# A change to a kernel

A Trainium2 kernel in Tile. Each change is traced through the code before it is run; then its result is given, and at the end why.

## The inputs

From the reference program:

~~~python
kernel_name = 'mk_gps_d4_gnn_r8_c858e6'
~~~

The reference program's inputs, by name, type and shape:

~~~text
x: float32 [1250, 512]
src: int32 [21250]
dst: int32 [21250]
edge_attr_2: float32 [21250, 2]
edge_weight: float32 [21250]
L0_gnn_Wl: float32 [3, 512, 512]
L0_gnn_bl: float32 [3, 512]
L0_gnn_Wr: float32 [3, 512, 512]
L0_gnn_br: float32 [3, 512]
L0_gnn_We: float32 [3, 2, 512]
L0_gnn_att: float32 [3, 512]
L0_gnn_b_out: float32 [3, 512]
L0_gnn_gamma: float32 [3, 512]
L0_gnn_beta: float32 [3, 512]
L0_mix_W_qkv: float32 [512, 1536]
L0_mix_W_out: float32 [512, 512]
L0_mix_b_out: float32 [512]
L0_ffn_gate_w: float32 [1, 512, 8]
L0_ffn_experts: float32 [8, 512, 512]
L1_gnn_W1: float32 [512, 1024]
L1_gnn_att_src1: float32 [4, 256]
L1_gnn_att_dst1: float32 [4, 256]
L1_gnn_b1: float32 [1024]
L1_gnn_W2: float32 [1024, 1024]
L1_gnn_att_src2: float32 [4, 256]
L1_gnn_att_dst2: float32 [4, 256]
L1_gnn_b2: float32 [1024]
L1_gnn_fcW: float32 [1024, 512]
L1_gnn_fcb: float32 [512]
L1_mix_Wq: float32 [512, 512]
L1_mix_Wk: float32 [512, 512]
L1_mix_Wv: float32 [512, 512]
L1_mix_W1: float32 [512, 512]
L1_mix_W2: float32 [512, 512]
L1_ffn_gate_w: float32 [8, 512]
L1_ffn_gate_b: float32 [8]
L1_ffn_sw1: float32 [2, 256, 512]
L1_ffn_sb1: float32 [2, 256]
L1_ffn_sw2: float32 [2, 512, 256]
L1_ffn_sb2: float32 [2, 512]
L1_ffn_rw1: float32 [8, 256, 512]
L1_ffn_rb1: float32 [8, 256]
L1_ffn_rw2: float32 [8, 512, 256]
L1_ffn_rb2: float32 [8, 512]
L2_gnn_W_bases: float32 [512, 256]
L2_gnn_W_comb: float32 [512, 32]
L2_gnn_b_comb: float32 [32]
L2_gnn_conv_bias: float32 [512]
L2_gnn_W_res: float32 [512, 512]
L2_gnn_b_res: float32 [512]
L2_gnn_gamma: float32 [512]
L2_gnn_beta: float32 [512]
L2_mix_W_qkv: float32 [1536, 512]
L2_mix_W_out: float32 [512, 512]
L2_mix_b_out: float32 [512]
L2_ffn_rc_w1: float32 [512, 512, 3]
L2_ffn_rc_b1: float32 [512]
L2_ffn_rc_w2: float32 [10, 512, 3]
L2_ffn_rc_b2: float32 [10]
L2_ffn_sh_w1: float32 [256, 512, 9]
L2_ffn_sh_b1: float32 [256]
L2_ffn_sh_w2: float32 [512, 256, 1]
L2_ffn_sh_b2: float32 [512]
L2_ffn_e_w1: float32 [10, 512, 256]
L2_ffn_e_b1: float32 [10, 256]
L2_ffn_e_w2: float32 [10, 256, 512]
L2_ffn_e_b2: float32 [10, 512]
L2_ffn_ln_g: float32 [512]
L2_ffn_ln_b: float32 [512]
L3_gnn_W: float32 [512, 512]
L3_gnn_b: float32 [512]
L3_mix_w_qkv: float32 [1536, 512]
L3_mix_w_out: float32 [512, 512]
L3_mix_b_out: float32 [512]
L3_ffn_Wg: float32 [512, 32]
L3_ffn_W1: float32 [32, 512, 512]
L3_ffn_b1: float32 [32, 512]
L3_ffn_W2: float32 [32, 512, 512]
L3_ffn_b2: float32 [32, 512]
~~~

## The kernel

This version passes the check below. Parts that the changes do not touch are left out, as marked.

~~~python
from contextlib import ExitStack
import numpy as np
import concourse.bacc as bacc
import concourse.bass as bass
import concourse.tile as tile
from concourse import mybir
from concourse.bass_utils import run_bass_kernel_spmd
F32 = mybir.dt.float32
BF16 = mybir.dt.bfloat16
F16 = mybir.dt.float16
I32 = mybir.dt.int32
U32 = mybir.dt.uint32
U16 = mybir.dt.uint16
# ... lines 14 to 17 left out
D = 512
NT = 10
NP = NT * 128
# ... lines 21 to 25 left out
BIG = 1.0e30
SLICES = ((0, 512), (512, 512), (1024, 256))
CSL = ((0, 417), (417, 417), (834, 416))
CAP = 98
def rows(t):
    return LAST if t == NT - 1 else 128
class Net:
    def __init__(self, ctx, tc, I):
        self.tc, self.nc, self.I = tc, tc.nc, I
        nc = self.nc
        self.const = ctx.enter_context(tc.tile_pool(name="const", bufs=1))
        self.dram = ctx.enter_context(
            tc.tile_pool(name="dram", bufs=1, space=bass.MemoryType.DRAM))
        self.wp = ctx.enter_context(tc.tile_pool(name="weights", bufs=4))
        self.bp = ctx.enter_context(tc.tile_pool(name="biases", bufs=5))
        self.ps = ctx.enter_context(
            tc.tile_pool(name="psum", bufs=4, space=bass.MemoryType.PSUM))
        self.sm = ctx.enter_context(tc.tile_pool(name="small", bufs=2))
# ... lines 44 to 61 left out
        nc.vector.tensor_scalar(self.tri, ji, pi, None, op0=ALU.is_gt)
# ... lines 63 to 69 left out
    def mm(self, shape=(128, 512), dt=F32):
        return self.ps.tile(list(shape), dt, tag="mm", name="mm")
    def tp(self, shape, dt=F32):
        return self.ps.tile(list(shape), dt, tag="tp", name="tp")
    def evac(self, out, psum):
        self._evac ^= 1
        if self._evac:
            self.nc.scalar.copy(out, psum)
        else:
            self.nc.vector.tensor_copy(out, psum)
    def weight(self, src, k, n):
        w = self.wp.tile([128, k, n], F32, tag="w", name="w")
        self.nc.sync.dma_start(w, src.rearrange("(k p) n -> p k n", p=128))
        return w
    def rowvec(self, src, n=D):
        b = self.bp.tile([128, n], F32, tag="b", name="b")
        self.nc.sync.dma_start(b, src.unsqueeze(0).to_broadcast([128, n]))
        return b
# ... lines 88 to 91 left out
    def transpose_tile(self, dst, src, n=4):
        p = self.tp([128, n, 128])
        for c in range(n):
            self.nc.tensor.transpose(p[:, c, :], src[:, c * 128:(c + 1) * 128], self.ident)
        self.evac(dst, p)
    def transpose_all(self, dst, src):
        for t in range(NT):
            self.transpose_tile(dst[:, :, t * 128:(t + 1) * 128], src[:, t, :])
    def nat(self, xT, w, t, k=4, n0=0, n=512):
        p = self.mm([128, n])
        for c in range(k):
            self.nc.tensor.matmul(p, lhsT=xT[:, c, t * 128:(t + 1) * 128],
                                  rhs=w[:, c, n0:n0 + n], start=c == 0, stop=c == k - 1)
        return p
    def feat(self, w, xT, f, s, n, k=4):
        p = self.mm([128, n])
        for c in range(k):
            self.nc.tensor.matmul(p, lhsT=w[:, c, f * 128:(f + 1) * 128],
                                  rhs=xT[:, c, s:s + n], start=c == 0, stop=c == k - 1)
        return p
    def add_to_x(self, t, src):
        r = rows(t)
        self.nc.vector.tensor_tensor(self.x[:r, t, :], self.x[:r, t, :], src[:r], op=ALU.add)
    def stats(self, src, n=NT, eps=1e-5):
# ... lines 116 to 124 left out
        nc.vector.reciprocal(rs, rs)
        return mv, rs
    def layernorm(self, xn, xnT=None):
        mv, rs = self.stats(self.x)
        for t in range(NT):
            self.nc.vector.tensor_scalar(xn[:, t, :], self.x[:, t, :], mv[:, t, 0:1],
                                         rs[:, t:t + 1], op0=ALU.subtract, op1=ALU.mult)
            if xnT is not None:
                self.transpose_tile(xnT[:, :, t * 128:(t + 1) * 128], xn[:, t, :])
# ... lines 134 to 144 left out
    def bcast_T(self, dst, col):
        p = self.tp([128, 128])
        self.nc.tensor.transpose(p, col.to_broadcast([128, 128]), self.ident)
        self.evac(dst, p)
    def sort_edges(self):
# ... lines 150 to 156 left out
        tab = self.dram.tile([128 * T, 8], F32, name="edge_table")
        rowtab = self.dram.tile([128 * EC, 1], I32, name="row_table")
        with self.tc.tile_pool(name="sort", bufs=1) as p:
# ... lines 160 to 207 left out
            nc.vector.tensor_tensor(start, end, nt, op=ALU.subtract)
# ... lines 209 to 261 left out
    def count_edges(self, NB):
        nc = self.nc
        self.ctab = self.dram.tile([NP, NP + 4], F32, name="ctab")
        with self.tc.tile_pool(name="count", bufs=3) as p, \
                self.tc.tile_pool(name="count1", bufs=1) as p1:
            wide = p1.tile([128, NP], F16, name="wide")
# ... lines 268 to 282 left out
            for t in range(T):
# ... lines 284 to 287 left out
                for s, n in SLICES:
                    m = self.mm([128, n])
# ... lines 290 to 296 left out
                nc.scalar.activation(NB[:, t, :], q, AF.Copy, bias=-BIG, scale=BIG)
# ... lines 298 to 308 left out
            cm = p1.tile([128, NT], F32, name="cm")
            nc.vector.tensor_scalar(cm, s4[:, :, 2], 1.0, None, op0=ALU.max)
            nc.vector.reciprocal(cm, cm)
            mean = p1.tile([128, NT, 2], F32, name="mean")
            nc.vector.tensor_tensor(mean, s4[:, :, 0:2],
                                    cm.unsqueeze(2).to_broadcast([128, NT, 2]), op=ALU.mult)
            mtab = self.dram.tile([128 * T, 2], F32, name="mtab")
            mrec = p1.tile([128, T, 2], F32, name="mrec")
# ... lines 317 to 321 left out
            mrec2 = p1.tile([128, T, 2], F32, name="mrec2")
            nc.sync.dma_start(mrec2, mtab.rearrange("(p t) r -> p t r", t=T))
            nc.vector.tensor_tensor(self.rec[:, :, 3:5], self.rec[:, :, 3:5], mrec2, op=ALU.add)
    def linear_attention(self, xT, w_qkv, w_out, b_out, qscale, finish):
        nc = self.nc
        def phi(out, psum, n, scale):
            m = tmp.tile([128, 512], F32, tag="m", name="m")
            r = tmp.tile([128, 512], F32, tag="r", name="r")
            if scale == 1.0:
                nc.vector.tensor_scalar(m[:, :n], psum, 0.0, None, op0=ALU.min)
            else:
                nc.vector.tensor_scalar(m[:, :n], psum, scale, 0.0, op0=ALU.mult, op1=ALU.min)
            nc.scalar.activation(r[:, :n], psum, AF.Relu, scale=scale)
            nc.scalar.activation(m[:, :n], m[:, :n], AF.Exp)
            nc.vector.tensor_tensor(out, m[:, :n], r[:, :n], op=ALU.add)
        with self.tc.tile_pool(name="la", bufs=1) as p, \
                self.tc.tile_pool(name="latmp", bufs=2) as tmp:
            wk = self.weight(w_qkv[:, D:2 * D], 4, D)
            wv = self.weight(w_qkv[:, 2 * D:3 * D], 4, D)
            wq = self.weight(w_qkv[:, 0:D], 4, D)
# ... lines 342 to 344 left out
            for t in range(NT):
                phi(k[:, t, :], self.nat(xT, wk, t), D, 1.0)
                self.evac(v[:, t, :], self.nat(xT, wv, t))
            for f in range(4):
                for s, n in SLICES:
                    phi(q[:, f, s:s + n], self.feat(wq, xT, f, s, n), n, qscale)
            wo = self.weight(w_out, 4, D)
            bo = self.rowvec(b_out)
            kv = p.tile([128, 4, 128], F32, name="kv")
            ks = p.tile([128, 4, 128], F32, name="ks")
            for f in range(4):
                fs = slice(f * 128, (f + 1) * 128)
                a = self.mm([128, 128])
# ... lines 358 to 361 left out
                b = self.mm([128, 128])
# ... lines 363 to 368 left out
            for f in range(4):
                for s, n in SLICES:
                    num = self.mm([128, n])
                    nc.tensor.matmul(num, lhsT=kv[:, f, :], rhs=q[:, f, s:s + n],
                                     start=True, stop=True)
                    dps = self.mm([128, n])
# ... lines 375 to 377 left out
                    finish(den[:, :n], dps)
                    nc.vector.reciprocal(den[:, :n], den[:, :n])
                    nc.vector.tensor_tensor(q[:, f, s:s + n], num, den[:, :n], op=ALU.mult)
            for t in range(NT):
                o = tmp.tile([128, D], F32, tag="r", name="o")
                nc.vector.tensor_tensor(o, self.nat(q, wo, t), bo, op=ALU.add)
                self.add_to_x(t, o)
    def gatv2(self, k, cur, curT, NB, last):
        nc, I = self.nc, self.I
        tl = self.dram.tile([NP, D], F32, name="xl%d" % k)
        tr = self.dram.tile([NP, D], F32, name="xr%d" % k)
        H = self.dram.tile([NP, D + 1], F32, name="h%d" % k)
        wl = self.weight(I["L0_gnn_Wl"][k], 4, D)
        bl = self.rowvec(I["L0_gnn_bl"][k])
        wr = self.weight(I["L0_gnn_Wr"][k], 4, D)
        br = self.rowvec(I["L0_gnn_br"][k])
        att = self.rowvec(I["L0_gnn_att"][k])
        reset = self.reset
        with self.tc.tile_pool(name="gat", bufs=3) as p:
            we = self.bp.tile([128, D], F32, tag="b", name="we")[:2, :]
            nc.sync.dma_start(we, I["L0_gnn_We"][k])
            for t in range(NT):
                for w, b, dst in ((wl, bl, tl), (wr, br, tr)):
                    o = p.tile([128, D], F32, tag="s", name="o")
                    nc.vector.tensor_tensor(o, self.nat(curT, w, t), b, op=ALU.add)
                    nc.scalar.dma_start(dst[t * 128:(t + 1) * 128, :], o)
            mprev = p.tile([128, 1], F32, tag="m", name="m")
            nc.vector.memset(mprev, -BIG)
# ... lines 406 to 419 left out
            def right(t):
                xl, xr, ea = st[t]
                m = self.mm()
# ... lines 423 to 425 left out
            def logits(t):
# ... lines 427 to 431 left out
                junk = p.tile([128, D], F32, tag="s", name="junk")
                nc.vector.scalar_tensor_tensor(junk, s, 1.0, att, op0=ALU.mult, op1=ALU.mult,
                                               accum_out=lg)
                st[t] = [xl, lg]
            def spread(t):
                xl, lg = st[t]
                lr = self.tp([128, 128])
                nc.tensor.transpose(lr, lg.to_broadcast([128, 128]), self.ident)
                st[t] = [xl, lr]
            def weights(t):
# ... lines 442 to 446 left out
                nc.vector.tensor_tensor_reduce(out=z, in0=lr, in1=NB[:, t, :], op0=ALU.add,
                                               op1=ALU.max, scale=1.0, scalar=m0, accum_out=m1)
                neg = p.tile([128, 1], F32, tag="neg", name="neg")
                nc.vector.tensor_scalar(neg, m1, -1.0, None, op0=ALU.mult)
                w = p.tile([128, 128], F32, tag="w", name="w")
                den = p.tile([128, 1], F32, tag="den", name="den", bufs=5)
                nc.scalar.activation(w, z, AF.Exp, bias=neg, accum_out=den)
                sc = p.tile([128, 1], F32, tag="sc", name="sc", bufs=5)
                nc.scalar.activation(sc, m0, AF.Exp, bias=neg)
# ... lines 456 to 464 left out
            def mix(t):
                xl, wT, den, sc = st[t]
                y = self.mm()
# ... lines 468 to 479 left out
            stages = ((mix, 7), (turn, 6), (spread, 5), (right, 3), (weights, 5), (logits, 4),
# ... lines 481 to 485 left out
        with self.tc.tile_pool(name="gato", bufs=2) as p:
            b = self.rowvec(I["L0_gnn_b_out"][k])
            ga = self.rowvec(I["L0_gnn_gamma"][k])
            be = self.rowvec(I["L0_gnn_beta"][k])
            for t in range(NT):
# ... lines 491 to 494 left out
                nc.vector.reciprocal(r, r)
# ... lines 496 to 499 left out
            for t in range(NT):
                if last:
                    self.add_to_x(t, cur[:, t, :])
                else:
                    self.transpose_tile(curT[:, :, t * 128:(t + 1) * 128], cur[:, t, :])
    def norm_relu(self, cur, gamma, beta):
        nc = self.nc
        mv, rs = self.stats(cur)
        for t in range(NT):
            c = cur[:, t, :]
            nc.vector.tensor_scalar(c, c, mv[:, t, 0:1], rs[:, t:t + 1],
                                    op0=ALU.subtract, op1=ALU.mult)
            nc.gpsimd.tensor_tensor(c, c, gamma, op=ALU.mult)
            nc.gpsimd.tensor_tensor(c, c, beta, op=ALU.add)
            nc.scalar.activation(c, c, AF.Relu)
    def layer0_attn(self):
        nc, I = self.nc, self.I
        with self.tc.tile_pool(name="l0", bufs=1) as p:
            xn = p.tile([128, NT, D], F32, name="xn")
            xnT = p.tile([128, 4, NP], F32, name="xnT")
            self.sort_edges()
            self.layernorm(xn, xnT)
            self.linear_attention(
                xnT, I["L0_mix_W_qkv"], I["L0_mix_W_out"], I["L0_mix_b_out"], 1.0,
                lambda o, d: nc.vector.tensor_scalar(o, d, 1e-6, None, op0=ALU.add))
            with self.tc.tile_pool(name="nb", bufs=1) as pb:
                NB = pb.tile([128, T, 128], BF16, name="NB")
                self.reset = pb.tile([128, T], F32, name="reset")
                nc.vector.tensor_scalar(self.reset, self.same, -1.0, 2.0 * BIG,
# ... lines 529 to 531 left out
                for k in range(3):
                    self.gatv2(k, xn, xnT, NB, k == 2)
# ... lines 534 to 540 left out
    def store_x(self, dst):
        nc = self.nc
        main = (NT - 1) * 128
        nc.sync.dma_start(dst[:main, :].rearrange("(t p) d -> p t d", p=128),
                          self.x[:, :NT - 1, :])
        nc.scalar.dma_start(dst[main:, :], self.x[:LAST, NT - 1, :])
    def layer0_ffn(self):
        nc, I = self.nc, self.I
        M = N // 8
        with self.tc.tile_pool(name="l0f", bufs=1) as p, \
                self.tc.tile_pool(name="l0ft", bufs=2) as tmp:
            xn = p.tile([128, NT, D], F32, name="xn")
            xnT = p.tile([128, 4, NP], F32, name="xnT")
            self.layernorm(xn, xnT)
# ... lines 555 to 558 left out
            for t in range(NT):
                r = rows(t)
                g = self.nat(xnT, gw, t, n=8)
                nc.vector.tensor_scalar(K[:r, t, :], g[:r], 1e-10, None, op0=ALU.max)
            for it in range(8):
# ... lines 564 to 568 left out
                nc.vector.reciprocal(cs, cs)
                nc.vector.tensor_tensor(K, K, cs.unsqueeze(1).to_broadcast([128, NT, 8]),
# ... lines 571 to 574 left out
                nc.vector.reciprocal(rs, rs)
                nc.vector.tensor_tensor(K, K, rs.unsqueeze(2).to_broadcast([128, NT, 8]),
                                        op=ALU.mult)
            KT = p.tile([8, NP], F32, name="KT")
            for t in range(NT):
                q = self.tp([8, 128])
                nc.tensor.transpose(q, K[:, t, :], self.ident)
                self.evac(KT[:, t * 128:(t + 1) * 128], q)
# ... lines 583 to 599 left out
            nc.vector.scalar_tensor_tensor(sel[:, 0, :N], KT[:, :N], 0.5, sel[:, 1, :N],
                                           op0=ALU.is_gt, op1=ALU.mult)
# ... lines 602 to 612 left out
            nc.vector.reciprocal(cnt, cnt)
            nc.vector.tensor_tensor(G, G, cnt.unsqueeze(2).to_broadcast([128, NT, 8]),
                                    op=ALU.mult)
            for e in range(8):
                w = self.weight(I["L0_ffn_experts"][e], 4, D)
                for t in range(NT):
                    self.add_scaled(t, self.nat(xnT, w, t), G[:, t, e:e + 1])
# ... lines 620 to 623 left out
    def global_attention(self, xn, xnT):
        nc, I = self.nc, self.I
        with self.tc.tile_pool(name="ga", bufs=3) as big, \
                self.tc.tile_pool(name="ga1", bufs=1) as p1, \
                self.tc.tile_pool(name="gatmp", bufs=3) as tmp:
            def large(shape):
                return big.tile(shape, F32, tag="big", name="big")
            wk = self.weight(I["L1_mix_WkT"], 4, D)
            kT = large([128, 4, NP])
            mx = p1.tile([128, 4], F32, name="mx")
            sm = p1.tile([128, 4], F32, name="sm")
            for f in range(4):
                for s, n in SLICES:
                    self.evac(kT[:, f, s:s + n], self.feat(wk, xnT, f, s, n))
                nc.vector.tensor_reduce(mx[:, f:f + 1], kT[:, f, :N], AX.X, ALU.max)
                nc.vector.tensor_scalar(mx[:, f:f + 1], mx[:, f:f + 1], -1.0, None, op0=ALU.mult)
                nc.scalar.activation(kT[:, f, :N], kT[:, f, :N], AF.Exp, bias=mx[:, f:f + 1],
                                     accum_out=sm[:, f:f + 1])
            nc.vector.reciprocal(sm, sm)
            ke = large([128, NT, D])
            for t in range(NT):
                q = self.tp([128, 4, 128])
                for f in range(4):
                    nc.tensor.transpose(q[:, f, :], kT[:, f, t * 128:(t + 1) * 128], self.ident)
                self.evac(ke[:, t, :].rearrange("p (f d) -> p f d", f=4), q)
            wv = self.weight(I["L1_mix_WvT"], 4, D)
            v = large([128, NT, D])
            for t in range(NT):
                self.evac(v[:, t, :], self.nat(xnT, wv, t))
            ctx = p1.tile([128, 4, D], F32, name="ctx")
            for f in range(4):
                c = self.mm()
                for t in range(NT):
                    r = rows(t)
                    nc.tensor.matmul(c, lhsT=ke[:r, t, f * 128:(f + 1) * 128], rhs=v[:r, t, :],
                                     start=t == 0, stop=t == NT - 1)
                nc.vector.tensor_scalar(ctx[:, f, :], c, sm[:, f:f + 1], None, op0=ALU.mult)
            wq = self.weight(I["L1_mix_WqT"], 4, D)
            qT = large([128, 4, NP])
            for t in range(NT):
                q = self.nat(xnT, wq, t)
                m = tmp.tile([128, 1], F32, tag="m", name="m")
                nc.vector.tensor_reduce(m, q, AX.X, ALU.max)
                nc.vector.tensor_scalar(m, m, -1.0, None, op0=ALU.mult)
                z = tmp.tile([128, 1], F32, tag="z", name="z")
                e = tmp.tile([128, D], F32, tag="e", name="e")
                nc.scalar.activation(e, q, AF.Exp, bias=m, accum_out=z)
                nc.vector.reciprocal(z, z)
                nc.vector.tensor_scalar(e, e, z, float(D) ** -0.5, op0=ALU.mult, op1=ALU.mult)
                self.transpose_tile(qT[:, :, t * 128:(t + 1) * 128], e)
            yT = large([128, 4, NP])
            for t in range(NT):
                a = self.nat(qT, ctx, t)
                nc.vector.tensor_tensor(xn[:, t, :], xn[:, t, :], a, op=ALU.add)
                self.transpose_tile(yT[:, :, t * 128:(t + 1) * 128], xn[:, t, :])
            w1 = self.weight(I["L1_mix_W1T"], 4, D)
            zT = large([128, 4, NP])
            for f in range(4):
                for s, n in SLICES:
                    self.evac(zT[:, f, s:s + n], self.feat(w1, yT, f, s, n))
            w2 = self.weight(I["L1_mix_W2T"], 4, D)
            for t in range(NT):
                r = rows(t)
                nc.gpsimd.tensor_tensor(self.x[:r, t, :], self.x[:r, t, :], xn[:r, t, :],
                                        op=ALU.add)
                self.add_to_x(t, self.nat(zT, w2, t))
    def attention_logits(self, xT, k, src, a_src, a_dst, a):
        nc, I = self.nc, self.I
        with self.tc.tile_pool(name="al", bufs=2) as p, \
                self.tc.tile_pool(name="al1", bufs=1) as p1:
            wa = p1.tile([128, k, 8], F32, name="wa")
            for h in range(4):
                w = self.weight(I[src][:, h * 256:(h + 1) * 256], k, 256)
                for i, name in enumerate((a_src, a_dst)):
                    att = self.rowvec(I[name][h], 256)
                    for c in range(k):
                        junk = p.tile([128, 256], F32, tag="junk", name="junk")
                        nc.vector.scalar_tensor_tensor(
                            junk, w[:, c, :], 1.0, att, op0=ALU.mult, op1=ALU.mult,
                            accum_out=wa[:, c, i * 4 + h:i * 4 + h + 1])
            for t in range(NT):
                self.evac(a[:, t, :], self.nat(xT, wa, t, k=k, n=8))
    def spread_rows(self, dst, cols):
        n = cols.shape[1]
        for i in range(0, n, 4):
            m = min(4, n - i)
            q = self.tp([128, m, 128])
            for j in range(m):
# ... lines 712 to 831 stand in the diff
        m8 = p.tile([128, 8], F32, tag="m8", name="m8")
        nc.vector.max(m8, v)
        i8 = p.tile([128, 8], U32, tag="i8", name="i8")
        nc.vector.max_index(i8, m8, v)
        f8 = p.tile([128, 8], F32, tag="f8", name="f8")
        nc.vector.tensor_copy(f8, i8)
        oh = []
        for j in range(2):
            o = p.tile([128, n], F32, tag="oh%d" % j, name="oh")
            nc.vector.tensor_scalar(o, self.iota[:, :n], f8[:, j:j + 1], None, op0=ALU.is_equal)
            oh.append(o)
        return m8, f8, oh
    def softmax(self, p, psum, n, bias=None):
        nc = self.nc
        e = p.tile([128, n], F32, tag="sme", name="sme")
        if bias is not None:
            nc.vector.tensor_tensor(e, psum, bias, op=ALU.add)
        else:
            nc.vector.tensor_copy(e, psum)
        m = p.tile([128, 1], F32, tag="smm", name="smm")
        nc.vector.tensor_reduce(m, e, AX.X, ALU.max)
        nc.vector.tensor_scalar(m, m, -1.0, None, op0=ALU.mult)
        z = p.tile([128, 1], F32, tag="smz", name="smz")
        nc.scalar.activation(e, e, AF.Exp, bias=m, accum_out=z)
        nc.vector.reciprocal(z, z)
        nc.vector.tensor_scalar(e, e, z, None, op0=ALU.mult)
        return e
    def layer1_ffn(self):
        nc, I = self.nc, self.I
        with self.tc.tile_pool(name="l1f", bufs=1) as p, \
                self.tc.tile_pool(name="l1ft", bufs=2) as tmp:
            xn = p.tile([128, NT, D], F32, name="xn")
            xnT = p.tile([128, 4, NP], F32, name="xnT")
            self.layernorm(xn, xnT)
            gw = p.tile([128, 4, 8], F32, name="gw")
            nc.sync.dma_start(gw, I["L1_ffn_gate_wT"].rearrange("(k p) n -> p k n", p=128))
            gb = self.rowvec(I["L1_ffn_gate_b"], 8)
            cw = p.tile([128, NT, 8], F32, name="cw")
            cwT = p.tile([10, NP], F32, name="cwT")
            nc.vector.memset(cwT, 1.0)
            b2 = p.tile([10, D], F32, name="b2")
            nc.sync.dma_start(b2[:8, :], I["L1_ffn_rb2"])
            nc.sync.dma_start(b2[8:10, :], I["L1_ffn_sb2"])
            for t in range(NT):
                pr = self.softmax(tmp, self.nat(xnT, gw, t, n=8), 8, gb)
                m8, f8, oh = self.top2(tmp, pr)
                nc.vector.tensor_scalar(cw[:, t, :], oh[0], m8[:, 0:1], None, op0=ALU.mult)
                nc.vector.scalar_tensor_tensor(cw[:, t, :], oh[1], m8[:, 1:2], cw[:, t, :],
                                               op0=ALU.mult, op1=ALU.add)
                q = self.tp([8, 128])
                nc.tensor.transpose(q, cw[:, t, :], self.ident)
                self.evac(cwT[:8, t * 128:(t + 1) * 128], q)
            def hidden(w1, b1):
                w = self.weight(w1, 4, 256)
                b = self.colvec(b1, 2)
                hT = tmp.tile([128, 2, NP], F32, tag="hT", name="hT", bufs=3)
                for f in range(2):
                    for s, n in SLICES:
                        nc.scalar.activation(hT[:, f, s:s + n], self.feat(w, xnT, f, s, n),
                                             AF.Gelu, bias=b[:, f:f + 1])
                return hT
            hs, ws = [], []
            for i in range(2):
                hs.append(hidden(I["L1_ffn_sw1T"][i], I["L1_ffn_sb1"][i]))
                ws.append(self.weight(I["L1_ffn_sw2T"][i], 2, D))
            for t in range(NT):
                ts = slice(t * 128, (t + 1) * 128)
                y = self.mm()
                for i in range(2):
                    for f in range(2):
                        nc.tensor.matmul(y, lhsT=hs[i][:, f, ts], rhs=ws[i][:, f, :],
                                         start=i + f == 0, stop=False)
                nc.tensor.matmul(y, lhsT=cwT[:, ts], rhs=b2, start=False, stop=True)
                self.add_to_x(t, y)
            for e in range(8):
                hT = hidden(I["L1_ffn_rw1T"][e], I["L1_ffn_rb1"][e])
                w = self.weight(I["L1_ffn_rw2T"][e], 2, D)
                for t in range(NT):
                    self.add_scaled(t, self.nat(hT, w, t, k=2), cw[:, t, e:e + 1])
    def layer2_attn(self):
        nc, I = self.nc, self.I
        with self.tc.tile_pool(name="l2", bufs=1) as p:
            xnT = p.tile([128, 4, NP], F32, name="xnT")
            with self.tc.tile_pool(name="l2n", bufs=1) as pn:
                xn = pn.tile([128, NT, D], F32, name="xn")
                self.layernorm(xn, xnT)
            self.linear_attention(
                xnT, I["L2_mix_W_qkvT"], I["L2_mix_W_outT"], I["L2_mix_b_out"], 1.0,
                lambda o, d: nc.vector.tensor_scalar(o, d, 1e-4, None, op0=ALU.max))
            with self.tc.tile_pool(name="egc", bufs=2) as tmp, \
                    self.tc.tile_pool(name="egc1", bufs=1) as p1:
                dinv = p1.tile([128, NT], F32, name="dinv")
# ... lines 924 to 926 left out
                nc.vector.reciprocal(dinv, dinv)
                wb = self.weight(I["L2_gnn_W_bases"], 4, 256)
                wc = self.weight(I["L2_gnn_W_comb"], 4, 32)
                wr = self.weight(I["L2_gnn_W_res"], 4, D)
                bc = self.rowvec(I["L2_gnn_b_comb"], 32)
                b1 = self.rowvec(I["L2_gnn_conv_bias"])
                b2 = self.rowvec(I["L2_gnn_b_res"])
                bases = p1.tile([128, NT, 256], F32, name="bases")
                comb = p1.tile([128, NT, 32], F32, name="comb")
                for t in range(NT):
                    nc.vector.tensor_scalar(bases[:, t, :], self.nat(xnT, wb, t, n=256),
                                            dinv[:, t:t + 1], None, op0=ALU.mult)
                    nc.vector.tensor_tensor(comb[:, t, :], self.nat(xnT, wc, t, n=32), bc,
                                            op=ALU.add)
                out = p1.tile([128, NT, D], F32, name="out")
                for t in range(NT):
                    o = out[:, t, :]
                    nc.vector.tensor_tensor(o, self.nat(xnT, wr, t), b1, op=ALU.add)
# ... lines 945 to 949 left out
                    y = self.mm([128, 256])
# ... lines 951 to 957 left out
                    for b in range(4):
                        m = tmp.tile([128, 8, 64], F32, tag="m", name="m")
                        nc.vector.tensor_tensor(
                            m, wt[:, :, b:b + 1].to_broadcast([128, 8, 64]),
                            ag[:, b:b + 1, :].to_broadcast([128, 8, 64]), op=ALU.mult)
                        nc.gpsimd.tensor_tensor(o, o, m.rearrange("p h f -> p (h f)"),
                                                op=ALU.add)
                self.norm_relu(out, self.rowvec(I["L2_gnn_gamma"]),
                               self.rowvec(I["L2_gnn_beta"]))
                for t in range(NT):
                    self.add_to_x(t, out[:, t, :])
    def layer2_ffn(self):
        nc, I = self.nc, self.I
        with self.tc.tile_pool(name="l2f", bufs=1) as p:
# ... lines 972 to 975 left out
            xT = xp[:, :, 4:4 + NP]
            self.layernorm(z, xT)
# ... lines 978 to 987 left out
            with self.tc.tile_pool(name="l2c", bufs=2) as cp, \
                    self.tc.tile_pool(name="l2c1", bufs=1) as cp1:
# ... lines 990 to 993 left out
                for f in range(4):
                    w = cp.tile([128, 12, 128], F32, tag="cw", name="cw")
                    nc.sync.dma_start(w, I["L2_ffn_rc_w1p"][f])
                    for s, n in CSL:
                        y = self.mm([128, n])
                        conv(y, w, xp, 3, 3, s, n)
                        nc.scalar.activation(rc[:, f, 1 + s:1 + s + n], y, AF.Gelu,
                                             bias=b1[:, f:f + 1])
# ... lines 1002 to 1004 left out
                nc.sync.dma_start(rb2, I["L2_ffn_rc_b2"].unsqueeze(1))
                for s, n in CSL:
                    y = self.mm([10, n])
# ... lines 1008 to 1010 left out
                for f in range(2):
                    w = cp.tile([128, 36, 128], F32, tag="cw", name="cw")
                    nc.sync.dma_start(w, I["L2_ffn_sh_w1p"][f])
                    for s, n in CSL:
                        y = self.mm([128, n])
                        conv(y, w, xp, 9, 0, s, n)
                        nc.scalar.activation(sh[:, f, s:s + n], y, AF.Silu, bias=sb1[:, f:f + 1])
# ... lines 1018 to 1022 left out
            nc.sync.dma_start(b2[10:11, :], I["L2_ffn_sh_b2"].unsqueeze(0))
            ws = self.weight(I["L2_ffn_sh_w2T"], 2, D)
            with self.tc.tile_pool(name="l2ft", bufs=2) as tmp:
                for t in range(NT):
# ... lines 1027 to 1032 left out
                    neg = tmp.tile([128, 1], F32, tag="neg", name="neg")
                    nc.vector.tensor_scalar(neg, m8[:, 0:1], -1.0, None, op0=ALU.mult)
                    ev = tmp.tile([128, 2], F32, tag="ev", name="ev")
                    tot = tmp.tile([128, 1], F32, tag="tot", name="tot")
                    nc.scalar.activation(ev, m8[:, 0:2], AF.Exp, bias=neg, accum_out=tot)
                    nc.vector.reciprocal(tot, tot)
# ... lines 1039 to 1045 left out
                    self.evac(gT[:10, ts], q)
                    y = self.mm()
# ... lines 1048 to 1052 left out
                for e in range(10):
                    w1 = self.weight(I["L2_ffn_e_w1"][e], 4, 256)
                    b1 = self.colvec(I["L2_ffn_e_b1"][e], 2)
                    w2 = self.weight(I["L2_ffn_e_w2"][e], 2, D)
                    hT = tmp.tile([128, 2, NP], F32, tag="hT", name="hT")
                    for f in range(2):
                        for s, n in SLICES:
                            y = self.feat(w1, xT, f, s, n)
# ... lines 1061 to 1064 left out
                            nc.scalar.activation(r[:, :n], y, AF.Relu, bias=b1[:, f:f + 1])
                            nc.scalar.activation(m[:, :n], m[:, :n], AF.Exp)
                            nc.vector.scalar_tensor_tensor(hT[:, f, s:s + n], m[:, :n], -1.0,
                                                           r[:, :n], op0=ALU.add, op1=ALU.add)
                    for t in range(NT):
                        nc.vector.scalar_tensor_tensor(z[:, t, :], self.nat(hT, w2, t, k=2),
                                                       gates[:, t, e:e + 1], z[:, t, :],
                                                       op0=ALU.mult, op1=ALU.add)
                ga = self.rowvec(I["L2_ffn_ln_g"])
                be = self.rowvec(I["L2_ffn_ln_b"])
                mv, rs = self.stats(z)
                for t in range(NT):
                    c = z[:, t, :]
                    nc.vector.tensor_scalar(c, c, mv[:, t, 0:1], rs[:, t:t + 1],
                                            op0=ALU.subtract, op1=ALU.mult)
                    nc.gpsimd.tensor_tensor(c, c, ga, op=ALU.mult)
                    nc.gpsimd.tensor_tensor(c, c, be, op=ALU.add)
                    self.add_to_x(t, c)
    def layer3_attn(self):
        nc, I = self.nc, self.I
        with self.tc.tile_pool(name="l3", bufs=1) as p:
            xnT = p.tile([128, 4, NP], F32, name="xnT")
            with self.tc.tile_pool(name="l3n", bufs=1) as pn:
                xn = pn.tile([128, NT, D], F32, name="xn")
                self.layernorm(xn, xnT)
            th = self.dram.tile([NP, D], F32, name="gcn_h")
            H = self.dram.tile([NP, D], F32, name="gcn_sum")
            with self.tc.tile_pool(name="gcn", bufs=3) as tmp:
                deg = self.s4[:, :, 3]
                pos = p.tile([128, NT], F32, name="pos")
                nc.vector.tensor_scalar(pos, deg, 0.0, None, op0=ALU.is_gt)
# ... lines 1096 to 1099 left out
                nc.vector.reciprocal(dinv, dinv)
                nc.vector.tensor_tensor(dinv, dinv, pos, op=ALU.mult)
                w = self.weight(I["L3_gnn_W"], 4, D)
                for t in range(NT):
                    o = tmp.tile([128, D], F32, tag="o", name="o")
                    nc.vector.tensor_scalar(o, self.nat(xnT, w, t), dinv[:, t:t + 1], None,
# ... lines 1106 to 1109 left out
                for t in range(T):
# ... lines 1111 to 1115 left out
                    y = self.mm()
# ... lines 1117 to 1122 left out
            self.linear_attention(
                xnT, I["L3_mix_w_qkvT"], I["L3_mix_w_outT"], I["L3_mix_b_out"], 0.125,
                lambda o, d: nc.vector.tensor_scalar(o, d, 1e-8, None, op0=ALU.add))
            with self.tc.tile_pool(name="gcno", bufs=3) as tmp:
                b = self.rowvec(I["L3_gnn_b"])
                for t in range(NT):
# ... lines 1129 to 1132 left out
                    self.add_to_x(t, h)
    def layer3_ffn(self):
        nc, I = self.nc, self.I
        NE, ROWS = 32, 32 * CAP
        buf = self.dram.tile([ROWS, D], F32, name="moe_in")
        obuf = self.dram.tile([ROWS, D], F32, name="moe_out")
        with self.tc.tile_pool(name="l3f", bufs=1) as p, \
                self.tc.tile_pool(name="l3ft", bufs=3) as tmp:
# ... lines 1141 to 1145 left out
            xn = p.tile([128, NT, D], F32, name="xn")
# ... lines 1147 to 1149 left out
            with self.tc.tile_pool(name="l3r", bufs=1) as pr:
                xnT = pr.tile([128, 4, NP], F32, name="xnT")
                self.layernorm(xn, xnT)
                wg = self.weight(I["L3_ffn_Wg"], 4, NE)
                seen = pr.tile([128, NE], F32, name="seen")
                nc.vector.memset(seen, 0.0)
                for t in range(NT):
                    pb = self.softmax(tmp, self.nat(xnT, wg, t, n=NE), NE)
                    m8, f8, oh = self.top2(tmp, pb)
# ... lines 1159 to 1161 left out
                    nc.vector.reciprocal(s, s)
# ... lines 1163 to 1169 left out
                    for j in range(2):
                        junk = tmp.tile([128, NE], F32, tag="junk", name="junk")
                        nc.vector.scalar_tensor_tensor(junk, rank, 1.0, oh[j], op0=ALU.mult,
                                                       op1=ALU.mult, accum_out=pos[:, j:j + 1])
                    nc.vector.tensor_tensor(seen, seen, both, op=ALU.add)
                    keep = tmp.tile([128, 2], F32, tag="keep", name="keep")
                    nc.vector.tensor_scalar(keep, pos, float(CAP), None, op0=ALU.is_lt)
                    nc.vector.tensor_tensor(w0[:, t, :], w0[:, t, :], keep, op=ALU.mult)
                    nc.vector.tensor_scalar(keep, keep, -65536.0, 65536.0, op0=ALU.mult,
                                            op1=ALU.add)
                    nc.vector.tensor_tensor(pos, pos, keep, op=ALU.add)
# ... lines 1181 to 1184 left out
                    for j in range(2):
                        self.scatter(buf, destI[:r, t, j:j + 1], xn[:r, t, :], "moe")
            b1 = p.tile([128, NE, 4], F32, name="b1")
            nc.sync.dma_start(b1, I["L3_ffn_b1p"])
            for e in range(NE):
                w1 = self.weight(I["L3_ffn_W1"][e], 4, D)
                w2 = self.weight(I["L3_ffn_W2"][e], 4, D)
                b2 = self.rowvec(I["L3_ffn_b2"][e])
# ... lines 1193 to 1195 left out
                xT = tmp.tile([128, 4, CAP], F32, tag="xT", name="xT")
# ... lines 1197 to 1200 left out
                self.evac(xT, q)
                hT = tmp.tile([128, 4, CAP], F32, tag="hT", name="hT")
                for f in range(4):
                    nc.scalar.activation(hT[:, f, :], self.feat(w1, xT, f, 0, CAP), AF.Relu,
                                         bias=b1[:, e, f:f + 1])
                y = self.mm([CAP, D])
                for f in range(4):
                    nc.tensor.matmul(y, lhsT=hT[:, f, :], rhs=w2[:, f, :],
# ... lines 1209 to 1219 left out
            nc.vector.tensor_tensor(w0, w0, some.unsqueeze(2).to_broadcast([128, NT, 2]),
                                    op=ALU.mult)
            for t in range(NT):
                self.add_scaled(t, xn[:, t, :], none[:, t:t + 1])
# ... lines 1224 to 1227 left out
def layout(inputs):
    a = {k: np.asarray(v) for k, v in inputs.items()}
    n = 128 * EC
    src, dst = np.zeros(n, np.int32), np.full(n, 4096, np.int32)
    src[:E], dst[:E] = a.pop("src"), a.pop("dst")
    src[E:E2] = dst[E:E2] = np.arange(N)
# ... lines 1234 to 1238 left out
    a["src2"], a["dst2"] = src.reshape(128, EC), dst.reshape(128, EC)
# ... lines 1240 to 1253 left out
def kernel(**inputs):
    arrays = layout(inputs)
    nc = bacc.Bacc("TRN2", target_bir_lowering=False, num_devices=1)
    I = {k: nc.dram_tensor(k, v.shape, mybir.dt.from_np(v.dtype), kind="ExternalInput").ap()
         for k, v in arrays.items()}
    out = nc.dram_tensor("out", (N, D), F32, kind="ExternalOutput").ap()
    with tile.TileContext(nc) as tc, ExitStack() as ctx:
# ... lines 1261 to 1273 left out
~~~

## The check

Each version is built for the chip and then run in the instruction-level simulator with its race detector on. The run must end, and the outputs must be finite and agree with the reference within bounds. A version can fail by a data race, a semaphore race, a deadlock, NaN or inf, wrong values, a read of memory that it has not written, or a refusal by the build. The simulator fills memory that was never written with NaN and refuses most reads of bytes that still belong to an earlier tile. Tile gives a tile its slot at its first write; tiles of one tag take their slots in the order in which the code first writes them, while other ready work may be reordered; a deadlock over slots is found when the kernel is built.

## Change 1, to the kernel above

~~~diff
--- before.py
+++ after.py
@@ -712,120 +712,127 @@
                 self.nc.tensor.transpose(q[:, j, :], cols[:, i + j:i + j + 1]
                                          .to_broadcast([128, 128]), self.ident)
             self.evac(dst[:, i * 128:(i + m) * 128].rearrange("p (m j) -> p m j", m=m), q)
-    def largest_logits(self, a, top, C):
+    def load_counts(self, C, ntab):
         nc = self.nc
-        with self.tc.tile_pool(name="ll", bufs=2) as p, \
-                self.tc.tile_pool(name="ll1", bufs=1) as p1:
-            ar = p1.tile([128, 4, NP], F32, name="ar")
-            for h in range(4):
-                self.spread_rows(ar[:, h, :], a[:, :, h])
-            low = p1.tile([128, 1], F32, name="low")
-            nc.vector.memset(low, -3.0 * BIG)
+        with self.tc.tile_pool(name="lc", bufs=3) as p:
             for t in range(NT):
                 ct = p.tile([128, NP], F32, tag="ct", name="ct")
                 nc.sync.dma_start(ct, self.ctab[t * 128:(t + 1) * 128, :NP])
                 self.transpose_counts(C[:, :, t * 128:(t + 1) * 128], ct)
-                neg = p.tile([128, NP], F32, tag="neg", name="neg")
+                neg = p.tile([128, NP], BF16, tag="neg", name="neg")
                 nc.vector.tensor_scalar(neg, ct, 0.0, -BIG, op0=ALU.is_equal, op1=ALU.mult)
-                for h in range(4):
-                    junk = p.tile([128, NP], F32, tag="junk", name="junk")
-                    nc.vector.tensor_tensor_reduce(out=junk, in0=ar[:, h, :], in1=neg,
-                                                   op0=ALU.add, op1=ALU.max, scale=1.0,
-                                                   scalar=low, accum_out=top[:, t, h:h + 1])
-            nc.vector.tensor_tensor(top, top, a[:, :, 4:8], op=ALU.add)
-            nc.vector.scalar_tensor_tensor(top, top, 0.2, top, op0=ALU.mult, op1=ALU.max)
+                nc.scalar.dma_start(ntab[t * 128:(t + 1) * 128, :], neg)
+    def largest_logits(self, p, a, ntab, h, top):
+        nc = self.nc
+        ar = p.tile([128, NP], F32, tag="ar", name="ar")
+        self.spread_rows(ar, a[:, :, h])
+        for t in range(NT):
+            neg = p.tile([128, NP], BF16, tag="neg", name="neg", bufs=3)
+            nc.sync.dma_start(neg, ntab[t * 128:(t + 1) * 128, :])
+            junk = p.tile([128, NP], F32, tag="junk", name="junk", bufs=1)
+            nc.vector.tensor_tensor_reduce(out=junk, in0=ar, in1=neg, op0=ALU.add, op1=ALU.max,
+                                           scale=1.0, scalar=self.low,
+                                           accum_out=top[:, t:t + 1])
+        nc.vector.tensor_tensor(top, top, a[:, :, 4 + h], op=ALU.add)
+        nc.vector.scalar_tensor_tensor(top, top, 0.2, top, op0=ALU.mult, op1=ALU.max)
     def transpose_counts(self, dst, ct):
         for s in range(0, NT, 4):
             m = min(4, NT - s)
             self.transpose_tile(dst[:, s:s + m, :], ct[:, s * 128:(s + m) * 128], m)
-    def gat_dense(self, xT, k, layer, finish):
+    def gat_dense(self, xT, k, layer, C, ntab, finish):
         nc, I = self.nc, self.I
         names = ["L1_gnn_%s%d" % (n, layer) for n in ("W", "att_src", "att_dst", "b")]
         with self.tc.tile_pool(name="gd", bufs=2) as p, \
                 self.tc.tile_pool(name="gd1", bufs=1) as p1:
             a = p1.tile([128, NT, 8], F32, name="a")
             self.attention_logits(xT, k, names[0], names[1], names[2], a)
-            top = p1.tile([128, NT, 4], F32, name="top")
-            C = p1.tile([128, NT, NP], U16, name="C")
-            self.largest_logits(a, top, C)
-            with self.tc.tile_pool(name="gdh", bufs=2) as q, \
-                    self.tc.tile_pool(name="gdh1", bufs=1) as q1:
-                for h in range(4):
-                    w = self.weight(I[names[0]][:, h * 256:(h + 1) * 256], k, 256)
-                    bias = self.rowvec(I[names[3]][h * 256:(h + 1) * 256], 256)
-                    hh = q1.tile([128, NT, 257], F32, tag="hh", name="hh")
-                    nc.vector.memset(hh[:, :, 256:], 1.0)
-                    for t in range(NT):
-                        self.evac(hh[:, t, :256], self.nat(xT, w, t, k=k, n=256))
-                    for c in range(5):
-                        drow = q.tile([128, 256], F32, tag="drow", name="drow")
-                        self.spread_rows(drow, a[:, 2 * c:2 * c + 2, 4 + h])
-                        crow = q.tile([128, 256], F32, tag="crow", name="crow")
-                        self.spread_rows(crow, top[:, 2 * c:2 * c + 2, h])
-                        ex = q.tile([128, NT, 256], F32, tag="ex", name="ex")
-                        for s in range(0, NT, 5):
-                            u = q.tile([128, 5, 256], F32, tag="u", name="u")
-                            for j in range(5):
-                                nc.vector.tensor_scalar(u[:, j, :], drow, a[:, s + j, h:h + 1],
-                                                        None, op0=ALU.add)
-                            nc.vector.scalar_tensor_tensor(u, u, 0.2, u, op0=ALU.mult,
-                                                           op1=ALU.max)
-                            nc.gpsimd.tensor_tensor(
-                                u, crow.unsqueeze(1).to_broadcast([128, 5, 256]), u,
-                                op=ALU.subtract)
-                            nc.scalar.activation(u, u, AF.Relu)
-                            nc.scalar.activation(u, u, AF.Exp, scale=-1.0)
-                            nc.vector.tensor_tensor(ex[:, s:s + 5, :], u,
-                                                    C[:, s:s + 5, c * 256:(c + 1) * 256],
-                                                    op=ALU.mult)
-                        for i in range(2):
-                            y = self.mm([128, 257])
-                            for s in range(NT):
-                                nc.tensor.matmul(y, lhsT=ex[:, s, i * 128:(i + 1) * 128],
-                                                 rhs=hh[:, s, :], start=s == 0, stop=s == NT - 1)
-                            r = p.tile([128, 1], F32, tag="r", name="r")
-                            nc.vector.tensor_scalar(r, y[:, 256:], 1e-16, None, op0=ALU.add)
-                            nc.vector.reciprocal(r, r)
-                            o = p.tile([128, 256], F32, tag="o", name="o")
-                            nc.vector.scalar_tensor_tensor(o, y[:, :256], r, bias, op0=ALU.mult,
-                                                           op1=ALU.add)
-                            nc.scalar.activation(o, o, AF.Relu)
-                            finish(h, 2 * c + i, o)
+            a2 = p1.tile([128, NT, 8], F32, name="a2")
+            nc.vector.tensor_scalar(a2, a, 0.2, None, op0=ALU.mult)
+            for h in range(4):
+                w = self.weight(I[names[0]][:, h * 256:(h + 1) * 256], k, 256)
+                bias = self.rowvec(I[names[3]][h * 256:(h + 1) * 256], 256)
+                top = p.tile([128, NT], F32, tag="top", name="top")
+                self.largest_logits(p, a, ntab, h, top)
+                d1 = p.tile([128, NT], F32, tag="d1", name="d1")
+                nc.vector.tensor_tensor(d1, a[:, :, 4 + h], top, op=ALU.subtract)
+                d2 = p.tile([128, NT], F32, tag="d2", name="d2")
+                nc.vector.tensor_tensor(d2, a2[:, :, 4 + h], top, op=ALU.subtract)
+                hh = p1.tile([128, NT, 257], F32, tag="hh", name="hh")
+                nc.vector.memset(hh[:, :, 256:], 1.0)
+                for t in range(NT):
+                    self.evac(hh[:, t, :256], self.nat(xT, w, t, k=k, n=256))
+                for s0, n in SLICES:
+                    m, t0 = n // 128, s0 // 128
+                    r1 = p.tile([128, 512], F32, tag="r1", name="r1")
+                    self.spread_rows(r1[:, :n], d1[:, t0:t0 + m])
+                    r2 = p.tile([128, 512], F32, tag="r2", name="r2")
+                    self.spread_rows(r2[:, :n], d2[:, t0:t0 + m])
+                    ys = [self.mm([128, 257]) for i in range(m)]
+                    for s in range(NT):
+                        e1 = p.tile([128, 512], F32, tag="e1", name="e1", bufs=6)
+                        nc.scalar.activation(e1[:, :n], r1[:, :n], AF.Exp, bias=a[:, s, h:h + 1])
+                        e2 = p.tile([128, 512], F32, tag="e2", name="e2", bufs=4)
+                        nc.scalar.activation(e2[:, :n], r2[:, :n], AF.Exp, bias=a2[:, s, h:h + 1])
+                        nc.vector.tensor_tensor(e1[:, :n], e1[:, :n], e2[:, :n], op=ALU.max)
+                        nc.vector.scalar_tensor_tensor(e1[:, :n], e1[:, :n], 1.0,
+                                                       C[:, s, s0:s0 + n],
+                                                       op0=ALU.min, op1=ALU.mult)
+                        for i in range(m):
+                            nc.tensor.matmul(ys[i], lhsT=e1[:, i * 128:(i + 1) * 128],
+                                             rhs=hh[:, s, :], start=s == 0, stop=s == NT - 1)
+                    for i in range(m):
+                        y = ys[i]
+                        r = p.tile([128, 1], F32, tag="r", name="r")
+                        nc.vector.tensor_scalar(r, y[:, 256:], 1e-16, None, op0=ALU.add)
+                        nc.vector.reciprocal(r, r)
+                        o = p.tile([128, 256], F32, tag="o", name="o")
+                        nc.vector.scalar_tensor_tensor(o, y[:, :256], r, bias, op0=ALU.mult,
+                                                       op1=ALU.add)
+                        nc.scalar.activation(o, o, AF.Relu)
+                        finish(h, t0 + i, o)
     def layer1_attn(self):
         nc, I = self.nc, self.I
         h1 = self.dram.tile([1024, NP], F32, name="h1")
-        with self.tc.tile_pool(name="l1a", bufs=1) as p:
-            xnT = p.tile([128, 4, NP], F32, name="xnT")
-            with self.tc.tile_pool(name="l1b", bufs=1) as pb:
-                xn = pb.tile([128, NT, D], F32, name="xn")
-                self.layernorm(xn, xnT)
-                self.global_attention(xn, xnT)
-            with self.tc.tile_pool(name="l1c", bufs=3) as po:
-                def keep(h, t, o):
+        ntab = self.dram.tile([NP, NP], BF16, name="ntab")
+        with ExitStack() as late:
+            with self.tc.tile_pool(name="l1a", bufs=1) as p:
+                xnT = p.tile([128, 4, NP], F32, name="xnT")
+                with self.tc.tile_pool(name="l1b", bufs=1) as pb:
+                    xn = pb.tile([128, NT, D], F32, name="xn")
+                    self.layernorm(xn, xnT)
+                    self.global_attention(xn, xnT)
+                pg = late.enter_context(self.tc.tile_pool(name="l1g", bufs=1, side="right"))
+                C = pg.tile([128, NT, NP], U16, name="C")
+                self.low = pg.tile([128, 1], F32, name="low")
+                nc.vector.memset(self.low, -3.0 * BIG)
+                self.load_counts(C, ntab)
+                with self.tc.tile_pool(name="l1c", bufs=3) as po:
+                    def keep(h, t, o):
+                        oT = po.tile([128, 2, 128], F32, tag="oT", name="oT")
+                        self.transpose_tile(oT, o, 2)
+                        dst = h1[h * 256:(h + 1) * 256, t * 128:(t + 1) * 128]
+                        nc.sync.dma_start(dst.rearrange("(c p) n -> p c n", p=128), oT)
+                    self.gat_dense(xnT, 4, 1, C, ntab, keep)
+            with self.tc.tile_pool(name="l1d", bufs=1) as p, \
+                    self.tc.tile_pool(name="l1e", bufs=2) as po:
+                hT = p.tile([128, 8, NP], F32, name="hT")
+                for c in range(8):
+                    nc.sync.dma_start(hT[:, c, :], h1[c * 128:(c + 1) * 128, :])
+                fcb = self.rowvec(I["L1_gnn_fcb"])
+                for t in range(NT):
+                    self.add_to_x(t, fcb)
+                fcw = {}
+                def project(h, t, o):
+                    if h not in fcw:
+                        fcw[h] = self.weight(I["L1_gnn_fcW"][h * 256:(h + 1) * 256, :], 2, D)
                     oT = po.tile([128, 2, 128], F32, tag="oT", name="oT")
                     self.transpose_tile(oT, o, 2)
-                    dst = h1[h * 256:(h + 1) * 256, t * 128:(t + 1) * 128]
-                    nc.sync.dma_start(dst.rearrange("(c p) n -> p c n", p=128), oT)
-                self.gat_dense(xnT, 4, 1, keep)
-        with self.tc.tile_pool(name="l1d", bufs=1) as p, \
-                self.tc.tile_pool(name="l1e", bufs=2) as po:
-            hT = p.tile([128, 8, NP], F32, name="hT")
-            nc.sync.dma_start(hT, h1.rearrange("(c p) n -> p c n", p=128))
-            fcb = self.rowvec(I["L1_gnn_fcb"])
-            for t in range(NT):
-                self.add_to_x(t, fcb)
-            fcw = {}
-            def project(h, t, o):
-                if h not in fcw:
-                    fcw[h] = self.weight(I["L1_gnn_fcW"][h * 256:(h + 1) * 256, :], 2, D)
-                oT = po.tile([128, 2, 128], F32, tag="oT", name="oT")
-                self.transpose_tile(oT, o, 2)
-                y = self.mm()
-                for c in range(2):
-                    nc.tensor.matmul(y, lhsT=oT[:, c, :], rhs=fcw[h][:, c, :],
-                                     start=c == 0, stop=c == 1)
-                self.add_to_x(t, y)
-            self.gat_dense(hT, 8, 2, project)
+                    y = self.mm()
+                    for c in range(2):
+                        nc.tensor.matmul(y, lhsT=oT[:, c, :], rhs=fcw[h][:, c, :],
+                                         start=c == 0, stop=c == 1)
+                    self.add_to_x(t, y)
+                self.gat_dense(hT, 8, 2, C, ntab, project)
     def top2(self, p, v):
         nc = self.nc
         n = v.shape[1]
~~~

### Trace

1. Hunks in diff order.
 - `load_counts(C, ntab)`: pool `lc` (bufs 3), tags `ct` F32 and `neg` BF16. It fills `C` and writes the mask to DRAM `ntab`.
 - `largest_logits(p, a, ntab, h, top)`: one head at a time, tags `ar`, `neg` (3), `junk` (1); reads `self.low`; writes `top` [128, 10].
 - `gat_dense`: new `a2`, `d1`, `d2`, `r1`, `r2`, `e1` (6), `e2` (4); four PSUM accumulators `ys`. The subtract/Relu/Exp(-u) chain becomes two Exp, a max and a min.
 - `layer1_attn`: DRAM `ntab`; pool `l1g` on the right side, held by `late`; `C` and `self.low` shared by both layers; `hT` loaded in eight DMAs.

2. Writers before readers. `self.low` is set by `nc.vector.memset(self.low, -3.0 * BIG)` before `load_counts` and both `gat_dense` calls. `ntab` rows t*128..t*128+127 are written for t = 0..9, covering 0..1279 and all 1280 columns; the reads use the same rows. `C[:, :, t*128:(t+1)*128]` is filled with source blocks 0..3, 4..7, 8..9, so all ten exist. Both the store (scalar queue) and the load (sync queue) go through the tile `ntab`, whose read-after-write Tile tracks with a semaphore. The separate issuing queues alone would not order them. `hT[:, c, :]` covers c = 0..7, the 1024 rows of `h1`. No unwritten bytes found here.

3. Does `l1g` break the nesting of pools? It is opened inside `l1a` and closes after `l1d`. It sits on `side="right"`, apart from the left stack where `l1a` closes and `l1d` opens. It is the only right pool in the printed lines, so its end does not cross another.

4. PSUM slots. `mm` has 4 slots and `tp` 4, together 8 banks. `ys` of m = 4 takes all four `mm` slots, 257*4 = 1028 bytes each, one bank apiece. Each accumulator has its own bank, so the four `start=s == 0` clears do not touch one another's bits; the Trainium skill confines a clear to the output's own bank. Can `project` wait for ever for a fifth `mm`? For i = 0, `y[:, 256:]` and `y[:, :256]` are read before `finish`, and nothing later reads `ys[0]`. Its slot frees with no dependence on the `project` matmul. At i = 1 `ys[1]` is likewise read before the next request; at i = 3 the same. The third slice has m = 2, needing two slots. No cycle.

5. SBUF rotations. `e1` is read by m matmuls in its own s trip, so six slots recycle. `hh` has one slot; the next head's memset follows the last matmul of the previous head. `fcw[h]` and the head weight `w` share four slots; the newest request displaces only weights whose head is over. `bias` lives through one head with five slots and one new `b` per head after `attention_logits`. These close.

6. Space in the second layer: `hT` 40960, `C` 25600, `ar` 10240, `neg` 7680, `junk` 5120, `r1`+`r2` 8192, `e1` 12288, `e2` 8192, `o` 2048, `hh` 10280, `a`+`a2` 640, `oT` 2048, which is 133288 bytes. Weights add 32768, biases 10240 and `x` about 20480: 196776 before the omitted constants and small tiles. The limit is about 208 KiB, leaving about 16 KB. The constants are in left-out lines, so the total cannot be finished; no overflow is shown.

7. Operands. `neg` as BF16 holds -1e30 approximately, since BF16 has the fp32 exponent range. `tensor_tensor_reduce` mixes F32 and BF16 inputs, which VectorE converts to fp32, and accumulates into F32 `top`. Exp bias operands are [128, 1] F32. `C` as U16 converts likewise. Legal by those lines.

8. Algebra for an ordinary destination. With s = a_src + a_dst, `e1` = exp(s - top) and `e2` = exp(0.2s - top). Exp is increasing, so their max is exp(lrelu(s) - top). `min` with 1 matches the old Relu clamp, and multiplying by `C` removes non-neighbours. The values agree.

9. Range, where the Relu stood before the exponent. Old: `u = crow - u`, then Relu, then Exp with scale -1, so the exponential never exceeded 1. New: Exp runs first and `op0=ALU.min` clamps afterwards. Which arguments can be large? CSL ends at 834 + 416 = 1250 nodes while NP = 1280. `src[E:E2] = dst[E:E2] = np.arange(N)` gives self edges to real nodes only, and the padding edges have dst 4096. Destinations 1250..1279 therefore have no edge in the visible layout; the lines that fill `ctab` are left out, but a zero count is what the layout implies.

10. Follow destination 1270 in tile 9. `ct` is 0 throughout, so `neg` is about -1e30 in every column. `ar + neg` is about -1e30, above `low` = -3e30, so `top` is about -1e30. Adding a_dst changes nothing; `max(0.2*top, top)` gives about -2e29. `d1 = a_dst - top` is about +2e29, and so is `d2`. `spread_rows` transposes these into r1[:, 246], since 1270 - 1024 = 246; the values are finite there.

11. At the third slice, n = 256, every trip s = 0, 5, 9 runs `activation(e1, r1, AF.Exp, bias=a[:, s, h:h+1])` on 2e29 plus a small number. Fp32 exp overflows near 88.7, so e1 receives +inf in the padding columns, and e2 does too. Does it spread? max(inf, inf) = inf, min(inf, 1) = 1, and 1 * C = 0. The matmul sees 0, and the result is finite: 0 times 1e16 plus bias. So the output would be unharmed, but inf has been written to SBUF and read by VectorE on the way, in the first head of the first layer. The old chain had Relu(-2e29 - x) = 0 and exp = 1 there.

12. Weighing. Races, slots and algebra close; space is tight without a shown overflow. The one event that follows on every schedule is +inf in `e1` and `e2` for the thirty padded destinations, if their counts are zero as the layout implies. The final `min` hides it from the output, so a check of outputs alone would let it through; a check of values on the way would stop at that activation. The forecast is a non-finite intermediate at the third slice.

Verdict before the run: it produces NaN or inf (chance of passing: 40 in 100).

### Result

The version produced NaN or inf.

~~~text
NonfiniteError: dt.float32@r1_36057_set:[[512, 128], [1, 256]]_acted has 3840 nonfinite elements, 11.71875%
~~~

## Trying a fix

Step 11 holds: the `_acted` tile from `r1` at 256 columns has 3840 = 30 * 128 nonfinite elements of 32768, the padded destinations' `Exp`. The repair must bound `top` from below without moving ordinary maxima; the seed `self.low` does so for both layers.

~~~diff
--- before.py
+++ after.py
@@ -805,5 +805,5 @@
                 C = pg.tile([128, NT, NP], U16, name="C")
                 self.low = pg.tile([128, 1], F32, name="low")
-                nc.vector.memset(self.low, -3.0 * BIG)
+                nc.vector.memset(self.low, -100.0)
                 self.load_counts(C, ntab)
                 with self.tc.tile_pool(name="l1c", bufs=3) as po:
~~~

A padded destination now reduces to -100, so `top` is about -20 and both exponents are about 20 plus small logits: finite, then multiplied by zero. A real maximum above -100 is unchanged, and a lower one only rescales numerator and denominator. No instruction or byte is added. The remaining risks are a non-neighbour logit more than 88 above `top`, most likely in the second layer, and a fault that this stop hid. Chance of passing: 84 in 100.

The patched version passed the check.

The run confirms that a `top` of about -20 for empty rows passes the check, where the equally finite -2e29 did not; it was not run on a chip. The patch cures the overflow in the empty rows and takes back no part of the change. "must bound `top`" is too strong: clamping `d1` and `d2` would also do. "only rescales" is false: the added 1e-16 is not rescaled, so it weighs more for a maximum below -100. Non-neighbour logits far above `top` stay unbounded before `op0=ALU.min`.

## Why change 1 failed

The rule comes from the message: the simulator rejects a non-finite activation result, even where later code would clamp it. Before the change, Relu ran before the Exp with `scale=-1.0`, so the exponential stayed at or below 1 whatever an empty row held.

On a chip (not run) the code would likely be unharmed. If the overflow gives +inf, max keeps it, `op0=ALU.min` with 1.0 makes it 1, and the zero count in `C` makes it 0. The Trainium skill gives exp(+Inf) as +Inf; the argument here is large but finite.

The trace in hindsight. The forecast was right, for the real cause. Step 11 decided it and holds. Steps 9 and 10 rested on the left-out lines that fill `ctab`; the message's thirty columns fit the zero counts they assumed. Step 12 left open whether a value on the way is checked; the result settles that it is. Step 6's total stayed open for the constants, but the build got as far as a run, so the space sufficed. The patched version's pass fits the slots and order of steps 2 to 5.

To carry over. When a change moves a clamp from before an exponential to after it, put the sentinel of an empty or padded row through the exponent by hand, because this simulator rejects an infinite intermediate even where a later min and a zero factor would remove it.
